# Masked 16-head cross-attention with output projection, residual and LayerNorm

A Trainium2 kernel in Tile, and a series of changes to it. Each change is traced through the code, then its result is given.

The kernel handles 64 query tiles of 128 rows under `tc.manual_schedule()`, in the order given by 30 rounds of `PERIOD` and then by `ORDER`. TensorE computes the query, key, value and output projections with hi/lo float32r splits, and `scores` fills four PSUM banks per tile. VectorE adds the mask bias and takes the negated row maximum in `maxima`, ScalarE runs `exps` with row sums, and GpSimd normalises `pbuf`. VectorE block transposes and DMAs regroup the weights into `PT` tiles for the value matmuls, and bank `po` then receives the projection before LayerNorm; the residual is added to it afterwards, or put in the bank beforehand by `resid`. Tile derives the waits from the tiles each instruction reads and writes, and reuses the slots of each tag.

## The reference

~~~python
import numpy as np
import jax
import jax.numpy as jnp
def _softmax(x, axis=-1):
    return jax.nn.softmax(x, axis=axis)
def _gelu(x):
    return jax.nn.gelu(x, approximate=True)
def _silu(x):
    return jax.nn.silu(x)
def _sigmoid(x):
    return jax.nn.sigmoid(x)
def _layernorm(x, axis=-1, eps=1e-05):
    m = jnp.mean(x, axis=axis, keepdims=True)
    v = jnp.var(x, axis=axis, keepdims=True)
    return (x - m) / jnp.sqrt(v + eps)
def _scatter_add(tgt, idx, src, axis=0):
    return tgt.at[idx].add(src)
def _segment_sum(src, seg, n):
    return jax.ops.segment_sum(src, seg, n)
kernel_name = 'mk_xattn_seq_d1_seqx_r2_da25b8'
def setup_inputs(seed: int=0):
    np.random.seed(seed)
    _w = jnp.asarray
    def _rec_inputs():
        import jax
        import jax.numpy as jnp
        _rk = jax.random.key(seed)
        x = -0.0002928 + 1 * jax.random.normal(jax.random.fold_in(_rk, 1), (4, 2048, 512), jnp.float32)
        _lenS = 2048 - jax.random.randint(jax.random.fold_in(_rk, 7), (4,), 0, max(1, 2048 // 4) + 1, jnp.int32)
        _lenS2 = 77 - jax.random.randint(jax.random.fold_in(_rk, 8), (4,), 0, max(1, 77 // 4) + 1, jnp.int32)
        _ctx_1024P = jax.random.normal(jax.random.fold_in(_rk, 11), (4, 16, 512), jnp.float32)
        _ctx_1024c = jax.random.dirichlet(jax.random.fold_in(_rk, 511), 0.3 * jnp.ones((16,), jnp.float32), (4, 77))
        _ctx_1024t = jnp.einsum('bsk,bkd->bsd', _ctx_1024c, _ctx_1024P)
        _ctx_1024t = _ctx_1024t * jax.lax.rsqrt(jnp.mean(jnp.square(_ctx_1024t)) + 1e-12) * 0.953939
        ctx_1024 = -1.39393e-06 + 0.999914 * (_ctx_1024t + 0.3 * jax.random.normal(jax.random.fold_in(_rk, 611), (4, 77, 512), jnp.float32))
        _validS = jnp.arange(2048)[None, :] < _lenS[:, None]
        _validS2 = jnp.arange(77)[None, :] < _lenS2[:, None]
        _causal = jnp.tril(jnp.ones((2048, 2048), dtype=bool))
        mask_BxSxS2_bk1 = jnp.broadcast_to(_validS2[:, None, :], (4, 2048, 77))
        return (x, ctx_1024, mask_BxSxS2_bk1)
    x, ctx_1024, mask_BxSxS2_bk1 = _rec_inputs()
    def _L0_xattn_setup():
        import jax, jax.numpy as jnp
        import numpy as np
        B, S, D, H = (2, 1024, 512, 16)
        HD = D // H
        EPS = 1e-05
        key = jax.random.key(seed)
        ks = jax.random.split(key, 9)
        q = jax.random.normal(ks[0], (B, S, D), dtype=jnp.float32)
        k = jax.random.normal(ks[1], (B, S, D), dtype=jnp.float32)
        v = jax.random.normal(ks[2], (B, S, D), dtype=jnp.float32)
        sc = 1.0 / np.sqrt(D)
        wq = jax.random.normal(ks[3], (D, D), dtype=jnp.float32) * sc
        wk = jax.random.normal(ks[4], (D, D), dtype=jnp.float32) * sc
        wv = jax.random.normal(ks[5], (D, D), dtype=jnp.float32) * sc
        wo = jax.random.normal(ks[6], (D, D), dtype=jnp.float32) * sc
        gamma = jnp.ones((D,), dtype=jnp.float32)
        beta = jnp.zeros((D,), dtype=jnp.float32)
        causal = ~jnp.tril(jnp.ones((S, S), dtype=bool))
        mask = jnp.broadcast_to(causal, (B, S, S))
        return {'q': q, 'k': k, 'v': v, 'wq': wq, 'wk': wk, 'wv': wv, 'wo': wo, 'gamma': gamma, 'beta': beta, 'mask': mask}
    _L0_xattn_all = _L0_xattn_setup()
    _L0_xattn_in = {k: v for k, v in _L0_xattn_all.items() if k in ('wq', 'wk', 'wv', 'wo', 'gamma', 'beta')}
    del _L0_xattn_all
    return {'x': x, 'ctx_1024': ctx_1024, 'mask_BxSxS2_bk1': mask_BxSxS2_bk1, 'L0_xattn_wq': _L0_xattn_in['wq'], 'L0_xattn_wk': _L0_xattn_in['wk'], 'L0_xattn_wv': _L0_xattn_in['wv'], 'L0_xattn_wo': _L0_xattn_in['wo'], 'L0_xattn_gamma': _L0_xattn_in['gamma'], 'L0_xattn_beta': _L0_xattn_in['beta']}
def reference(x, ctx_1024, mask_BxSxS2_bk1, L0_xattn_wq, L0_xattn_wk, L0_xattn_wv, L0_xattn_wo, L0_xattn_gamma, L0_xattn_beta):
    import jax
    import jax.numpy as jnp
    def _L0_xattn_ref(q, k, v, wq, wk, wv, wo, gamma, beta, mask):
        import jax, jax.numpy as jnp
        import numpy as np
        B, S, D, H = (2, 1024, 512, 16)
        HD = D // H
        EPS = 1e-05
        Bq, Lq, _ = q.shape
        Lk = k.shape[1]
        qs = (q @ wq).reshape(Bq, Lq, H, HD).transpose(0, 2, 1, 3)
        ks_ = (k @ wk).reshape(Bq, Lk, H, HD).transpose(0, 2, 1, 3)
        vs = (v @ wv).reshape(Bq, Lk, H, HD).transpose(0, 2, 1, 3)
        scores = jnp.einsum('bhqd,bhkd->bhqk', qs, ks_) / jnp.sqrt(jnp.float32(HD))
        scores = jnp.where(mask[:, None, :, :], -jnp.inf, scores)
        attn_w = jax.nn.softmax(scores, axis=-1)
        attn = jnp.einsum('bhqk,bhkd->bhqd', attn_w, vs)
        attn = attn.transpose(0, 2, 1, 3).reshape(Bq, Lq, H * HD)
        out = attn @ wo + q
        mu = jnp.mean(out, axis=-1, keepdims=True)
        var = jnp.mean((out - mu) ** 2, axis=-1, keepdims=True)
        return (out - mu) / jnp.sqrt(var + EPS) * gamma + beta
    x = _L0_xattn_ref(x, ctx_1024, ctx_1024, L0_xattn_wq, L0_xattn_wk, L0_xattn_wv, L0_xattn_wo, L0_xattn_gamma, L0_xattn_beta, mask_BxSxS2_bk1)
    return x
_drawn_inputs = setup_inputs
def setup_inputs(seed=0):
    import zlib
    import numpy as np
    out = dict(_drawn_inputs(seed))
    spreads = {'L0_xattn_gamma': (1.0, 0.2), 'L0_xattn_beta': (0.0, 0.1)}
    factors = {}
    for name, (base, spread) in spreads.items():
        noise = np.random.default_rng([zlib.crc32(name.encode()), seed]).standard_normal(out[name].shape)
        drawn = base * np.exp(spread * noise) if base else spread * noise
        out[name] = jnp.asarray(drawn.astype(out[name].dtype))
    for name, factor in factors.items():
        out[name] = (out[name] * factor).astype(out[name].dtype)
    return out
~~~

## The kernel

This version passes the check below.

~~~python
import contextlib
from contextlib import ExitStack
import concourse.bass as bass
import concourse.tile as tile
from concourse import mybir
from concourse._compat import with_exitstack
F32 = mybir.dt.float32
F32R = mybir.dt.float32r
BF16 = mybir.dt.bfloat16
U8 = mybir.dt.uint8
AF = mybir.ActivationFunctionType
ALU = mybir.AluOpType
AX = mybir.AxisListType
PSUM = bass.MemoryType.PSUM
P = 128
D = 512
H = 16
HD = 32
NK = 77
TAIL_K = 19
NK2 = NK + TAIL_K
NP = H // 2
PW = 160
GH = 4
NG = H // GH
HEADS = [GH * g + j for j in range(GH) for g in range(NG)]
NC_D = D // P
BLK = 256
GRP = 2 * BLK
MASKED = -3.38e38
EPS = 1.0e-5
WARM = 9
NPB = 3
KSCALE = 1.0 / HD**0.5
LATE = 48
CUT = 30
PERIOD = """
Q0:1 P.3:5 e1.1:4 T0.3:3 v:7 P.9:5 t0:4 P.11:5 P.8:5 f0:8 k1:7 T1.0:3 P.5:5 Q1:1 a.1:6 T1.2:3 g:-1 e0.2:3 x1:4
r1:4 b.1:6 b.0:6 n1:4 e0.3:3 T1.3:3 O1:6 T1.1:3 e0.0:3 q1:1 f1:7 t1:4 e1.0:3 O0:6 q0:1 P.7:4 e1.3:3 r0:3 w0:8
+1:6 n0:3 P.2:4 s1:6 i:-1 P.4:4 w1:7 S0:2 k0:7 +0:6 P.10:4 j:-1 e1.2:3 V:5 P.6:4 T0.1:2 P.1:4 T0.0:2 e0.1:2 x0:4
T0.2:2 S1:2 P.0:4 s0:6 a.0:5
"""
ORDER = """
f44 g31 Q58 a24.1 P25.8s b24.0 e53.1 t52 P25.3g e54.0 T54.3 v23 x53 Q59 P25.9s q58 e54.2 r53 w44 b24.1 n53
P25.5s T55.0 e54.3 P25.11s T55.2 O48 T55.1 k47 r54 q59 n54 e55.2 t53 S56 e55.0 +48 P26.0s f47 X49 T55.3 P26.2s
e55.1 T56.0 P26.11s O49 T56.2 P26.3s i31 t54 P26.1s P26.10g e55.3 P26.5s j31 T56.1 P26.9s S57 T56.3 e56.0 r55
s49 V25 n55 e56.1 T57.0 T57.3 Q61 k46 T57.2 P26.8g a25.0 y49 e56.2 P26.7g T57.1 u49 t55 a25.1 S58 e57.2 P26.6g
s48 P27.9s P27.8g Q62 w47 P27.10g T58.0 e56.3 P27.4s P27.3g b25.0 P27.7s P26.4g y48 e57.0 x52 P27.2g r56 T58.1
P27.0s n56 Q60 q61 e57.1 P27.5s T58.3 P27.6s b25.1 e58.3 q62 P27.11g T58.2 S59 u48 x55 e57.3 t56 Q63 P27.1g
e58.2 r57 T59.0 n57 T59.1 e59.0 q60 T59.2 V26 e59.1 f46 T59.3 t57 e58.1 O50 q63 P28.4g a26.0 w46 z48 a26.1
P28.8s P28.7g b26.0 e58.0 P28.10g P28.0s z49 S60 P28.3g b26.1 e59.2 P28.2g +50 O53 P28.6g x54 r58 T60.1 w49 n58
e59.3 w48 T60.3 P28.9s T60.0 e60.3 T60.2 S61 t58 e60.1 X51 x57 P28.11s r59 T61.2 n59 e60.0 V27 P28.1s T61.0
P28.5s T61.1 e61.2 +53 O51 t59 e60.2 T61.3 P29.3g P29.11s s50 x56 S62 P29.2s a27.0 r60 u50 s51 e61.1 P29.8s O52
T62.0 P29.6s u51 b27.0 a27.1 P29.10s e61.3 T62.1 P29.9s P29.0g y51 b27.1 n60 e61.0 V28 +52 T62.2 r61 S63 T62.3
P29.4g a28.0 t60 a28.1 n61 X55 e62.1 b28.0 O55 P29.5a s52 e62.2 t61 u52 X54 e62.3 P29.7g b28.1 P30.2s P30.3g z51
X57 P30.8s P29.1g P30.4a T63.2 P30.1s O54 y52 P30.6s e62.0 T63.3 P30.11s T63.0 P30.0s e63.3 y50 w51 O57 r62 z50
P30.10s P30.7a T63.1 n62 w50 s53 e63.0 s54 V29 x59 P30.9a P30.5g z52 e63.1 t62 u53 O56 a29.1 y53 U62.5g U62.9s
U62.10a h63.0 U62.8s s55 m63.0 e63.2 x58 b29.1 w52 V30 z53 a29.0 h63.1 w53 U62.3a y55 s57 m63.1 U62.4a X59 b29.0
u55 a30.1 t63 a30.0 O59 U62.0a x61 y57 U63.6g U63.4s U62.11a y54 U62.1s U63.1a b30.0 u54 U62.6s O58 +56 U63.11s
U63.9a U63.10g b30.1 U63.5a U63.7g x60 z55 U63.3g z54 w55 O61 U63.0s s56 u57 U63.2s +58 U63.8g U62.7s z57 U62.2s
s58 u56 O60 x63 w54 +61 u58 s59 s61 u59 W63 +60 u61 x62 s60 W62 c63 w57 y59 X63 c62 d63 u60 d62 O63 y61 y58 z61
y60 X62 y56 z60 O62 z58 w60 w61 z56 w58 s63 z59 s62 u63 w59 w56 y63 u62 y62 z63 z62 w63 w62
"""
@with_exitstack
def xattn_layernorm(
    ctx: ExitStack,
    tc: tile.TileContext,
    x: bass.AP,
    xT: bass.AP,
    xT0: bass.AP,
    ctxT: bass.AP,
    mask: bass.AP,
    wq: bass.AP,
    wk: bass.AP,
    wv: bass.AP,
    wo: bass.AP,
    gamma: bass.AP,
    beta: bass.AP,
    out: bass.AP,
):
    nc = tc.nc
    NB = mask.shape[0]
    TPB = mask.shape[2]
    NT = NB * TPB
    NBLK = NT // 2
    ctx.enter_context(tc.manual_schedule())
    const = ctx.enter_context(tc.tile_pool(name="const", bufs=1))
    sb = ctx.enter_context(tc.tile_pool(name="sb", bufs=2))
    ps = ctx.enter_context(tc.tile_pool(name="ps", bufs=8, space=PSUM))
    def bank(name):
        return ps.tile([P, 512], F32, tag="mm", name=name)
    const.tile([P, 96], F32, name="pad")
    wqh = const.tile([P, NC_D, D], F32R, name="wqh")
    wql = const.tile([P, NC_D, D], F32R, name="wql")
    woh = const.tile([P, NC_D, D], F32R, name="woh")
    wol = const.tile([P, NC_D, D], F32R, name="wol")
    kct = const.tile([P, NG, NB, NK2], F32, name="kct")
    vsb = const.tile([NK2, NB, D], F32, name="vsb")
    gam = const.tile([P, D], F32, name="gam")
    bet = const.tile([P, D], F32, name="bet")
    small = const.tile([P, 128], F32, name="small")
    ident = const.tile([P, D // 2], F32, name="ident")
    warm = ident.bitcast(BF16)
    ident = ident[:, :P]
    mhalf, mneg, gates, eps = small[:, 0:2], small[:, 2:4], small[:, 4:5], small[:, 6:8]
    pbuf = [const.tile([P, NP, PW], F32, name=f"pbuf{i}") for i in range(NPB)]
    vm = small[:NK2, 64:128].rearrange("p (a r) -> p a r", a=2)
    stage_a = sb.tile([P, 2, NC_D, D], F32, tag="PT", name="stage_a")
    stage_b = sb.tile([P, 2, NC_D, D], F32, tag="PT", name="stage_b")
    ctx_f = sb.tile([P, NC_D, NB, NK2], F32, tag="B", name="ctx_f")
    ctx_h = sb.tile([P, NC_D, NB, NK2], F32R, tag="B", name="ctx_h")
    wvh = [sb.tile([P, D], F32R, tag="o", bufs=8, name=f"wvh{c}") for c in range(NC_D)]
    wv2 = [sb.tile([P, 2, D], F32R, tag=t, name=f"wvl{t}") for t in ("AH", "AL")]
    wvl = [wv2[c // 2][:, c % 2] for c in range(NC_D)]
    ctx_2 = [sb.tile([P, 2, NB, NK2], F32R, tag=t, name=f"ctx_l{t}") for t in ("AH", "AL")]
    ctx_s = [[ctx_h[:, c], ctx_2[c // 2][:, c % 2]] for c in range(NC_D)]
    def wview(w, c):
        return w[c * P : (c + 1) * P, :]
    def split(hi, lo, src):
        nc.scalar.copy(hi, src)
        nc.vector.tensor_tensor(lo, src, hi.bitcast(F32), ALU.subtract)
    def keys_of(h):
        return slice(TAIL_K, NK2) if h % 2 == 0 else slice(0, NK)
    fx, gx, qd, qp, bat, pts = {}, {}, {}, {}, {}, {}
    scs, nmax, sums, bts, at, pas = {}, {}, {}, {}, {}, {}
    od, pos, mvs, rns, vd, ris = {}, {}, {}, {}, {}, {}
    def load_xT(g, c):
        fx[g, c] = sb.tile([P, 2, GRP], F32, tag="xtf", name=f"xtf_{g}_{c}")
        nc.sync.dma_start(fx[g, c], xT[g, :, c : c + 2])
    def cast_xT(g, c):
        if g not in gx:
            gx[g] = [sb.tile([P, NC_D, GRP], F32R, tag=t, name=f"{t}_{g}") for t in ("xth", "xtl")]
        nc.scalar.copy(gx[g][0][:, c : c + 2], fx[g, c])
    def split_xT(g, c):
        h, l = (a[:, c : c + 2] for a in gx[g])
        nc.gpsimd.tensor_tensor(l, fx.pop((g, c)), h.bitcast(F32), ALU.subtract)
    def q_rows(pq, m, g, rs):
        h, l = gx[g]
        n = 0
        for c in range(NC_D):
            for w, r in ((wqh, h), (wqh, l), (wql, h)):
                nc.tensor.matmul(pq, w[:, c, m * P : (m + 1) * P], r[:, c, rs], start=(n == 0), stop=(n == 11))
                n += 1
    def q_visit(g, m):
        if g not in qd:
            qd[g] = sb.tile([P, NG, GRP], F32, tag="q", name=f"q_{g}")
        pq = qp[g, m] = bank(f"pq_{g}_{m}")
        if g:
            q_rows(pq, m, g, slice(0, GRP))
        else:
            for i in range(2):
                q_rows(pq[:, i * BLK : (i + 1) * BLK], m + i, 0, slice(BLK, GRP))
    def q_evac(g, m):
        pq = qp.pop((g, m))
        if g:
            nc.vector.tensor_copy(qd[g][:, m, :], pq)
        else:
            nc.vector.tensor_copy(qd[0][:, m : m + 2, BLK:], pq.rearrange("p (m r) -> p m r", m=2))
    def keys_part(pks, m, cs):
        for c in cs:
            n = 0
            for w, i in ((woh, 0), (woh, 1), (wol, 0)):
                nc.tensor.matmul(
                    pks[m][:, : NB * (NK + 1)],
                    w[:, c, m * P : (m + 1) * P],
                    ctx_s[c][i][:, :, : NK + 1],
                    start=(c == 0 and n == 0),
                    stop=(c == NC_D - 1 and n == 2),
                )
                n += 1
    def keys_evac(pks, m):
        for i, eng in ((m, nc.scalar), (m + 1, nc.vector)):
            pk = pks[i][:, : NB * (NK + 1)].rearrange("p (b k) -> p b k", b=NB)[:, :, :NK]
            for dst, src in ((kct[:, i, :, TAIL_K:], pk), (kct[:, i, :, :TAIL_K], pk[:, :, NK - TAIL_K :])):
                if eng is nc.scalar:
                    eng.activation(dst, src, AF.Copy, scale=KSCALE)
                else:
                    eng.tensor_scalar(dst, src, KSCALE, None, ALU.mult)
    def value_rows():
        vi = sb.tile([NK2, 2, 32], F32, tag="o", bufs=8, name="vi")
        for q0 in range(0, NK2, 32):
            for a, (z0, z1) in enumerate(((NK, NK2), (NK - TAIL_K, NK))):
                nc.vector.memset(vi[q0 : q0 + 32, a], 1.0)
                lo, hi = max(z0, q0), min(z1, q0 + 32)
                if lo < hi:
                    nc.vector.memset(vi[q0 : q0 + 32, a, lo - q0 : hi - q0], 0.0)
        nc.vector.transpose(vm, vi)
    def values(b):
        pv = bank(f"pv_{b}")
        n = 0
        for c in range(NC_D):
            for i, v in ((0, wvh), (0, wvl), (1, wvh)):
                nc.tensor.matmul(pv[:NK2, :], ctx_s[c][i][:, b, :], v[c], start=(n == 0), stop=(n == 11))
                n += 1
        vd[b] = pv
    def values_evac(b):
        pv = vd.pop(b)[:NK2].rearrange("p (q a d) -> p q a d", a=2, d=HD)
        for a in range(2):
            nc.vector.tensor_scalar(
                vsb[:, b].rearrange("p (q a d) -> p q a d", a=2, d=HD)[:, :, a], pv[:, :, a], vm[:, a, 0:1], None, ALU.mult
            )
    def load_wv():
        for c in range(NC_D):
            nc.sync.dma_start(stage_b[:, 0, c], wview(wv, c))
            nc.gpsimd.dma_start(wvh[c], wview(wv, c))
    def gate(src):
        nc.gpsimd.tensor_copy(gates, src)
    def split_wv():
        for c in range(NC_D):
            nc.vector.tensor_tensor(wvl[c], stage_b[:, 0, c], wvh[c].bitcast(F32), ALU.subtract)
    def load_wo():
        for c in range(NC_D):
            nc.sync.dma_start(stage_b[:, 1, c], wview(wo, c))
        nc.gpsimd.dma_start(woh, wo.rearrange("(c p) e -> p c e", p=P))
        nc.sync.dma_start(gam, gamma.to_broadcast((P, D)))
        nc.sync.dma_start(bet, beta.to_broadcast((P, D)))
    def split_wo(c):
        nc.vector.tensor_tensor(wol[:, c], stage_b[:, 1, c], woh[:, c].bitcast(F32), ALU.subtract)
    def load_mask(b):
        m8 = sb.tile([P, TPB, NK2], U8, tag="m8", bufs=1, name=f"m8_{b}")
        nc.sync.dma_start(m8, mask[b])
        mb = sb.tile([P, TPB, NK2], BF16, tag="mb", name=f"mb_{b}")
        bat[b] = (mb, m8)
    def mask_bias(b, t0, n=4):
        mb, m8 = bat[b]
        ts = slice(t0, t0 + n)
        nc.vector.tensor_scalar(mb[:, ts], m8[:, ts], MASKED, None, ALU.mult)
    def scores(t):
        qs = qd[t // 4]
        rs = slice((t % 4) * P, (t % 4) * P + P)
        nmax[t] = sb.tile([P, H], F32, tag="nm", bufs=3, name=f"nm_{t}")
        sums[t] = sb.tile([P, H], F32, tag="sum", bufs=3, name=f"sum_{t}")
        sc = scs[t] = [bank(f"sc_{t}_{j}") for j in range(GH)]
        for g in range(NG):
            for j in range(GH):
                q = slice(HD * j, HD * (j + 1))
                nc.tensor.matmul(
                    sc[j][:, g * NK : (g + 1) * NK],
                    qs[q, g, rs],
                    kct[q, g, t // TPB, keys_of(j)],
                    start=True,
                    stop=True,
                )
    def maxima(t, lo, hi):
        pb = pbuf[t % NPB]
        mb = bat[t // TPB][0]
        nm = nmax[t]
        for h in HEADS[lo:hi]:
            g, j = divmod(h, GH)
            nc.vector.tensor_tensor_reduce(
                pb[:, h // 2, (h % 2) * NK : (h % 2 + 1) * NK],
                scs[t][j][:, g * NK : (g + 1) * NK],
                mb[:, t % TPB, keys_of(h)],
                -1.0,
                3.0e38,
                ALU.add,
                ALU.min,
                accum_out=nm[:, h : h + 1],
            )
    def exps(t, lo, hi):
        pb = pbuf[t % NPB]
        for h in HEADS[lo:hi]:
            nc.scalar.activation(
                pb[:, h // 2, (h % 2) * NK : (h % 2 + 1) * NK],
                pb[:, h // 2, (h % 2) * NK : (h % 2 + 1) * NK],
                AF.Exp,
                bias=nmax[t][:, h : h + 1],
                scale=-1.0,
                accum_out=sums[t][:, h : h + 1],
            )
    def recip(t):
        ris[t] = sb.tile([P, H], F32, tag="ri", bufs=3, name=f"ri_{t}")
        nc.vector.reciprocal(ris[t], sums[t])
    def normalise(t):
        pv = pbuf[t % NPB][:, :, : 2 * NK].rearrange("p q (a k) -> p q a k", a=2)
        rv = ris[t].rearrange("p (q a) -> p q a", a=2)[:, :, :, None]
        nc.gpsimd.tensor_tensor(pv, pv, rv.to_broadcast((P, NP, 2, NK)), ALU.mult)
    def half_view(ap, r):
        return ap.rearrange("p (g r a) -> p g r a", r=2, a=2)[:, :, r]
    def recip_half(t, r):
        if t not in ris:
            ris[t] = sb.tile([P, H], F32, tag="ri", bufs=3, name=f"ri_{t}")
        nc.vector.reciprocal(half_view(ris[t], r), half_view(sums[t], r))
    def normalise_half(t, r):
        pv = pbuf[t % NPB].rearrange("p (g r) w -> p g r w", r=2)[:, :, r, : 2 * NK]
        pv = pv.rearrange("p g (a k) -> p g a k", a=2)
        rv = half_view(ris[t], r)[:, :, :, None]
        nc.gpsimd.tensor_tensor(pv, pv, rv.to_broadcast((P, NG, 2, NK)), ALU.mult)
    def transp(t):
        b, tt = divmod(t, 2)
        if b not in bts:
            bts[b] = sb.tile([P, 5, 2 * NP * 32], F32, tag="B", name=f"B_{b}")
        if b < NBLK - 1:
            bt = bts[b].rearrange("p c (q t r) -> p c q t r", q=NP, t=2)[:, :, :, tt, :]
        else:
            bt = bts[b].rearrange("p c (t q r) -> p c q t r", q=NP, t=2)[:, :, :, tt, :]
        nc.vector.transpose(
            bt.rearrange("p c q r -> p q c r"),
            pbuf[t % NPB].rearrange("p q (c r) -> p q c r", c=5),
        )
    def regroup_part(b, n, queue, cols=slice(0, 2 * NP * 32)):
        if b not in pts:
            pts[b] = sb.tile([P, 4, 2, 2 * NP * 32], F32, tag="PT", name=f"PT_{b}")
        c, i = divmod(n, 4)
        bt = bts[b][32 * i : 32 * i + 32, :, cols]
        src = bt[:, 2:3].to_broadcast((32, 2, cols.stop - cols.start)) if c == 2 else bt[:, c : c + 4 : 3]
        queue.dma_start(pts[b][32 * c : 32 * c + 32, i, :, cols], src)
    def regroup_tile(t, n, queue):
        tt = t % 2
        regroup_part(t // 2, n, queue, slice(tt * NP * 32, (tt + 1) * NP * 32))
    def av(b):
        pt = pts[b].rearrange("p i a (q t r) -> p i a q t r", q=NP, t=2)
        for i in range(2):
            pas[b, i] = bank(f"pa_{b}_{i}")
        for g in range(NG):
            for j in range(GH):
                h = g * GH + j
                nc.tensor.matmul(
                    pas[b, g // 2][HD * j : HD * (j + 1), (g % 2) * BLK : (g % 2 + 1) * BLK],
                    vsb[:, 2 * b // TPB, HD * h : HD * (h + 1)],
                    pt[:NK2, :, h % 2, h // 2].rearrange("p i t r -> p t i r"),
                    start=True,
                    stop=True,
                )
    def av_tile(t):
        b, tt = divmod(t, 2)
        pt = pts[b].rearrange("p i a (t q r) -> p i a t q r", q=NP, t=2)
        pas[b, tt] = bank(f"pa_{b}_{tt}")
        for g in range(NG):
            for j in range(GH):
                h = g * GH + j
                nc.tensor.matmul(
                    pas[b, tt][HD * j : HD * (j + 1), g * P : (g + 1) * P],
                    vsb[:, t // TPB, HD * h : HD * (h + 1)],
                    pt[:NK2, :, h % 2, tt, h // 2],
                    start=True,
                    stop=True,
                )
    def at_part(b, k, i, by_tile):
        if by_tile:
            return at[b][k][:, :, i * P : (i + 1) * P], pas[b, i].rearrange("p (m r) -> p m r", m=NG)
        return at[b][k][:, 2 * i : 2 * i + 2], pas[b, i].rearrange("p (m r) -> p m r", m=2)
    def av_hi(b, i, by_tile=False):
        if b not in at:
            at[b] = [sb.tile([P, NG, BLK], F32R, tag=t, name=f"{t}_{b}") for t in ("AH", "AL")]
        nc.scalar.copy(*at_part(b, 0, i, by_tile))
    def av_lo(b, i, by_tile=False):
        hv, pv = at_part(b, 0, i, by_tile)
        nc.vector.tensor_tensor(at_part(b, 1, i, by_tile)[0], pv, hv.bitcast(F32), ALU.subtract)
    def load_x(t):
        od[t] = sb.tile([P, D], F32, tag="o", bufs=8, name=f"o_{t}")
        nc.sync.dma_start(od[t], x[t * P : (t + 1) * P, :])
    def resid(t):
        pos[t] = bank(f"po_{t}")
        nc.tensor.matmul(pos[t], ident, od[t], start=True, stop=False)
    def o_proj(t):
        b, tt = divmod(t, 2)
        rs = slice(tt * P, tt * P + P)
        ah, al = at[b]
        first = t not in pos
        if first:
            pos[t] = bank(f"po_{t}")
        for c in range(NC_D):
            for n, (a, w) in enumerate(((ah, woh), (ah, wol), (al, woh))):
                nc.tensor.matmul(
                    pos[t],
                    a[:, c, rs],
                    w[:, c, :],
                    start=(first and c == 0 and n == 0),
                    stop=(c == NC_D - 1 and n == 2),
                )
    def residual(t):
        nc.vector.tensor_tensor(od[t], pos.pop(t), od[t], ALU.add)
    def moments(t):
        b, tt = divmod(t, 2)
        st = sb.tile([P, 6], F32, tag="st", bufs=3, name=f"st_{t}")
        nc.vector.bn_stats(st, od[t])
        if b not in mvs:
            mvs[b] = sb.tile([P, 2, 2], F32, tag="mv", bufs=3, name=f"mv_{b}")
        nc.vector.bn_aggr(mvs[b][:, tt, :], st)
    def rsqrt(b):
        rn = rns[b] = sb.tile([P, 2, 2], F32, tag="rn", bufs=3, name=f"rn_{b}")
        mv = mvs[b]
        nc.gpsimd.tensor_tensor(rn[:, 0, :], mv[:, :, 1], eps, ALU.add)
        nc.gpsimd.tensor_tensor(rn[:, 0, :], rn[:, 0, :], mhalf, ALU.pow)
        nc.gpsimd.tensor_tensor(rn[:, 1, :], mv[:, :, 0], rn[:, 0, :], ALU.mult)
        nc.gpsimd.tensor_tensor(rn[:, 1, :], rn[:, 1, :], mneg, ALU.mult)
    def scale(t):
        o = od[t]
        tt = t % 2
        rn = rns[t // 2]
        nc.scalar.activation(o, o, AF.Identity, bias=rn[:, 1, tt : tt + 1], scale=rn[:, 0, tt : tt + 1])
    def affine(t):
        o = od[t]
        nc.gpsimd.tensor_tensor(o, o, gam, ALU.mult)
        nc.gpsimd.tensor_tensor(o, o, bet, ALU.add)
    def store(t):
        nc.sync.dma_start(out[t * P : (t + 1) * P, :], od.pop(t))
    def moments_one(t):
        st = sb.tile([P, 6], F32, tag="st", bufs=3, name=f"st_{t}")
        nc.vector.bn_stats(st, pos.get(t, od[t]))
        mvs[t, 1] = sb.tile([P, 4], F32, tag="mvt", bufs=64 - LATE, name=f"mvt_{t}")
        nc.vector.bn_aggr(mvs[t, 1][:, :2], st)
    def rsqrt_one(t):
        mv = mvs[t, 1]
        nc.gpsimd.tensor_tensor(mv[:, 2:3], mv[:, 1:2], eps[:, :1], ALU.add)
        nc.gpsimd.tensor_tensor(mv[:, 2:3], mv[:, 2:3], mhalf[:, :1], ALU.pow)
    def centre(t):
        nc.vector.scalar_tensor_tensor(od[t], pos.pop(t, od[t]), mvs[t, 1][:, 0:1], gam, ALU.subtract, ALU.mult)
    def finish(t):
        nc.vector.scalar_tensor_tensor(od[t], od[t], mvs[t, 1][:, 2:3], bet, ALU.mult, ALU.add)
    nc.vector.memset(warm, 0.0)
    nc.gpsimd.memset(mhalf, -0.5)
    nc.gpsimd.memset(mneg, -1.0)
    nc.gpsimd.memset(eps, EPS)
    for pb in pbuf:
        nc.gpsimd.memset(pb[:, :, 2 * NK :], 0.0)
    pw = bank("pw")
    for i in range(WARM):
        nc.tensor.matmul(pw, warm[:, :P], warm, start=True, stop=True)
    for c in range(0, NC_D, 2):
        fx[0, c] = sb.tile([P, 2, GRP], F32, tag="xtf", name=f"xtf_0_{c}")
    gx[0] = [sb.tile([P, NC_D, GRP], F32R, tag=t, name=f"{t}_0") for t in ("xth", "xtl")]
    qd[0] = sb.tile([P, NG, GRP], F32, tag="q", name="q_0")
    x0h, x0l = (a[:, :, :BLK] for a in gx[0])
    f0 = {c: fx[0, c].rearrange("p c r -> p (c r)").rearrange("p (h c r) -> p h c r", h=2, c=2) for c in (0, 2)}
    for c in range(0, NC_D, 2):
        nc.sync.dma_start(f0[c][:, 0], xT0[0, :, c : c + 2])
        nc.sync.dma_start(stage_a[:, 0, c], wview(wq, c))
        nc.sync.dma_start(stage_a[:, 0, c + 1], wview(wq, c + 1))
    for c in range(0, NC_D, 2):
        nc.sync.dma_start(ctx_f[:, c : c + 2], ctxT[:, c : c + 2])
    for c in range(NC_D):
        nc.sync.dma_start(stage_a[:, 1, c], wview(wk, c))
    load_mask(0)
    for c in range(0, NC_D, 2):
        nc.sync.dma_start(f0[c][:, 1], xT0[1, :, c : c + 2])
    value_rows()
    pq0 = [bank(f"pq_0_{m}") for m in range(NG)]
    for c in range(NC_D):
        split(x0h[:, c], x0l[:, c], f0[c // 2 * 2][:, 0, c % 2])
        split(wqh[:, c], wql[:, c], stage_a[:, 0, c])
        for m in range(NG):
            for n, (w, r) in enumerate(((wqh, x0h), (wqh, x0l), (wql, x0h))):
                nc.tensor.matmul(
                    pq0[m][:, :BLK],
                    w[:, c, m * P : (m + 1) * P],
                    r[:, c, :],
                    start=(c == 0 and n == 0),
                    stop=(c == NC_D - 1 and n == 2),
                )
    for c in range(NC_D):
        split(ctx_s[c][0], ctx_s[c][1], ctx_f[:, c])
        split(woh[:, c], wol[:, c], stage_a[:, 1, c])
    for m in range(0, NG, 2):
        nc.scalar.copy(qd[0][:, m, :BLK], pq0[m][:, :BLK])
        nc.vector.tensor_copy(qd[0][:, m + 1, :BLK], pq0[m + 1][:, :BLK])
    pks = [bank(f"pk_{m}") for m in range(NG)]
    for c in range(NC_D):
        for m in range(NG):
            keys_part(pks, m, (c,))
    for c in range(0, NC_D, 2):
        split(*(a[:, c : c + 2, BLK:] for a in gx[0]), f0[c][:, 1])
    q_visit(0, 0)
    mask_bias(0, 0, 1)
    gate(stage_a[:, 1, NC_D - 1, D - 1 :])
    load_wv()
    for m in range(0, NG, 2):
        keys_evac(pks, m)
    for c in range(0, NC_D, 2):
        fx[1, c] = stage_a[:, 0, c : c + 2]
        nc.sync.dma_start(fx[1, c], xT[1, :, c : c + 2])
    for c in range(0, NC_D, 2):
        load_xT(2, c)
    q_evac(0, 0)
    tile_ops = {
        "S": scores, "r": recip, "n": normalise, "t": transp, "W": av_tile, "x": load_x, "X": resid, "O": o_proj,
        "+": residual, "u": rsqrt_one, "y": centre, "z": finish, "k": scale, "f": affine, "w": store,
    }
    tile_parts = {"T": maxima, "e": exps}
    visits = {"Q": q_visit, "q": q_evac}
    inputs = {"g": load_xT, "i": cast_xT, "j": split_xT}
    q4, by = H // 4, {"s": nc.sync, "a": nc.scalar, "g": nc.gpsimd}
    def do(op, k, part=0, queue="s"):
        if op in tile_ops:
            tile_ops[op](k)
        elif op in tile_parts:
            tile_parts[op](k, q4 * part, q4 * part + q4)
        elif op == "s":
            (moments_one if k >= LATE else moments)(k)
        elif op in "hm":
            (recip_half if op == "h" else normalise_half)(k, part)
        elif op in visits:
            visits[op](*divmod(k, 4))
        elif op in inputs:
            inputs[op](k // 2, k % 2 * 2)
        elif op == "P":
            regroup_part(k, part, by[queue])
        elif op == "U":
            regroup_tile(k, part, by[queue])
        elif op == "V":
            av(k)
        elif op == "v":
            rsqrt(k)
        elif op in "ab":
            (av_hi if op == "a" else av_lo)(k, part)
        else:
            (av_hi if op == "c" else av_lo)(k // 2, k % 2, True)
    def idents():
        nc.gpsimd.memset(ident, 0.0)
        nc.gpsimd.affine_select(ident, ident, [[-1, P]], ALU.not_equal, 1.0, base=0, channel_multiplier=1)
    extra = {
        (2, "S1"): [(q_visit, 0, 2), (load_wo,), (idents,)],
        (3, "T0.3"): [(mask_bias, 0, 1, 3)],
        (3, "T1.1"): [(q_evac, 0, 2), (split_wv,)],
        (3, "S1"): [(values, 0), (values, 1)],
        (4, "T1.1"): [(values_evac, 0), (values_evac, 1), (split_wo, 0), (split_wo, 1)],
        (4, "S1"): [(values, 2), (values, 3)],
        (5, "T1.1"): [(values_evac, 2), (values_evac, 3), (split_wo, 2), (split_wo, 3)],
    }
    for m in range(1, NB):
        extra[TPB // 2 * m, "S0"] = [(load_mask, m)]
    for k in range(1, NT // 4):
        extra.setdefault((min(2 * k + 1, CUT - 1), "T1.1"), []).append((mask_bias, *divmod(4 * k, TPB)))
    first = {"Q": 4, "q": 4, "g": 6, "i": 2, "j": 2}
    for p in range(CUT):
        for word in PERIOD.split():
            name, lag = word.split(":")
            op, (i, part) = name[0], (name[1:] + ".").split(".")[:2]
            k = p - int(lag)
            if i:
                k = 2 * k + int(i)
            if k >= first.get(op, 0):
                do(op, k, int(part or 0))
            for f, *args in extra.get((p, name), ()):
                f(*args)
    for word in ORDER.split():
        op, (k, part) = word[0], (word[1:] + ".").split(".")[:2]
        queue = part[-1:] if part[-1:].isalpha() else ""
        do(op, int(k), int(part[: len(part) - len(queue)] or 0), queue or "s")
def kernel(
    x,
    ctx_1024,
    mask_BxSxS2_bk1,
    L0_xattn_wq,
    L0_xattn_wk,
    L0_xattn_wv,
    L0_xattn_wo,
    L0_xattn_gamma,
    L0_xattn_beta,
):
    import numpy as np
    import concourse.bacc as bacc
    from concourse.bass_utils import run_bass_kernel_spmd
    x = np.asarray(x)
    c = np.asarray(ctx_1024)
    mk = np.asarray(mask_BxSxS2_bk1)
    B, S, Dm = x.shape
    NKc = c.shape[1]
    N = B * S
    xf = np.ascontiguousarray(x.reshape(N, Dm))
    arrays = {
        "x": xf,
        "xT": np.ascontiguousarray(xf.reshape(N // GRP, GRP, Dm // P, P).transpose(0, 3, 2, 1)),
        "xT0": np.ascontiguousarray(xf[:GRP].reshape(2, BLK, Dm // P, P).transpose(0, 3, 2, 1)),
        "ctxT": np.ascontiguousarray(
            np.concatenate([c, c[:, NK - TAIL_K :]], 1).reshape(B, NK2, Dm // P, P).transpose(3, 2, 0, 1)
        ),
        "mask": np.ascontiguousarray(
            np.concatenate([mk[..., NK - TAIL_K :], mk], 2).reshape(B, S // P, P, NK2).transpose(0, 2, 1, 3)
        ),
        "wq": np.ascontiguousarray(L0_xattn_wq),
        "wk": np.ascontiguousarray(L0_xattn_wk),
        "wv": np.ascontiguousarray(L0_xattn_wv),
        "wo": np.ascontiguousarray(L0_xattn_wo),
        "gamma": np.ascontiguousarray(L0_xattn_gamma).reshape(1, Dm),
        "beta": np.ascontiguousarray(L0_xattn_beta).reshape(1, Dm),
    }
    nc = bacc.Bacc("TRN2", target_bir_lowering=False, num_devices=1, dynamic_dma_scratch_size=8192)
    args = [
        nc.dram_tensor(n, a.shape, mybir.dt.from_np(a.dtype), kind="ExternalInput").ap() for n, a in arrays.items()
    ]
    o = nc.dram_tensor("out", (N, Dm), F32, kind="ExternalOutput").ap()
    with tile.TileContext(nc, schedule_with_timeline_sim=True) as tc:
        xattn_layernorm(tc, *args, o)
    r = run_bass_kernel_spmd(nc, [arrays], core_ids=[0])
    return r.results[0]["out"].reshape(B, S, Dm)
~~~

## The check

Each version is built for the chip and then run in the instruction-level simulator with its race detector on. The run must end, and the outputs must be finite and agree with the reference within bounds. A version can fail by a data race (a PSUM bank conflict among them), a semaphore race, a deadlock, NaN or inf, wrong values, a read of memory that it has not written, or a refusal by the build. The simulator fills memory that was never written with NaN and refuses most reads of bytes that still belong to an earlier tile. Tile gives a tile its slot at its first write; tiles of one tag take their slots in the order in which the code first writes them, while other ready work may be reordered; a deadlock over slots is found when the kernel is built.

## Change 1, to the kernel above

~~~diff
--- before.py
+++ after.py
@@ -27,7 +27,7 @@
 NC_D = D // P
 BLK = 256
 GRP = 2 * BLK
-MASKED = -3.38e38
+MASKED = -3.0e38
 EPS = 1.0e-5
 WARM = 9
 NPB = 3
@@ -224,7 +224,7 @@
     def mask_bias(b, t0, n=4):
         mb, m8 = bat[b]
         ts = slice(t0, t0 + n)
-        nc.vector.tensor_scalar(mb[:, ts], m8[:, ts], MASKED, None, ALU.mult)
+        nc.vector.tensor_scalar(mb[:, ts], m8[:, ts], MASKED, 10.0, ALU.mult, ALU.mult)
     def scores(t):
         qs = qd[t // 4]
         rs = slice((t % 4) * P, (t % 4) * P + P)
~~~

The change sets `MASKED` to -3.0e38 and has `mask_bias` multiply the product by a further 10.0, so a masked key's bias in `mb` is formed beyond the finite fp32 range. Two things are to be checked: whether every query row keeps an unmasked key so that `nmax` stays finite, and whether masked entries of `pbuf` pass from `maxima` through `exps` as exact zeros.

`_lenS2` is drawn from 58 to 77, and `mask_BxSxS2_bk1` is true for keys below it. The reference gives those keys -inf, so at least 58 of 77 keys in every row are masked; a draw of 77 would make the reference itself NaN. `maxima` scales each sum by -1.0 and reduces with `ALU.min` from 3.0e38. A masked entry turns into +inf and loses to that start, so `nmax` is finite.

A masked byte is 1. The first multiply gives -3.0e38 and the second asks for -3.0e39, past the largest finite fp32 of about 3.4e38, so `mb` receives -inf. `mask_bias(0, 0, 1)` stores it for tile 0. The first `maxima` reads `mb[:, t % TPB, keys_of(h)]`, 77 columns of which at least 58 are infinite, before any score reaches `pbuf`.

On the chip `exps` would still give zeros, since the Trainium skill's ScalarE LUT page lists exp of -Inf as 0. The check, however, counts an inf as failure, and this operand of `maxima` is full of them.

Verdict: it produces NaN or inf.

Result: the version produced NaN or inf.

~~~text
NonfiniteError: mb_0_128 has 9472 nonfinite elements, 96.1038961038961%
~~~

## Change 2, to the kernel above

~~~diff
--- before.py
+++ after.py
@@ -30,6 +30,7 @@
 MASKED = -3.38e38
 EPS = 1.0e-5
 WARM = 9
+SR = 64
 NPB = 3
 KSCALE = 1.0 / HD**0.5
 LATE = 48
@@ -232,15 +233,16 @@
         sums[t] = sb.tile([P, H], F32, tag="sum", bufs=3, name=f"sum_{t}")
         sc = scs[t] = [bank(f"sc_{t}_{j}") for j in range(GH)]
         for g in range(NG):
-            for j in range(GH):
-                q = slice(HD * j, HD * (j + 1))
-                nc.tensor.matmul(
-                    sc[j][:, g * NK : (g + 1) * NK],
-                    qs[q, g, rs],
-                    kct[q, g, t // TPB, keys_of(j)],
-                    start=True,
-                    stop=True,
-                )
+            for r0 in range(0, P, SR):
+                for j in range(GH):
+                    q = slice(HD * j, HD * (j + 1))
+                    nc.tensor.matmul(
+                        sc[j][r0 : r0 + SR, g * NK : (g + 1) * NK],
+                        qs[q, g, rs.start + r0 : rs.start + r0 + SR],
+                        kct[q, g, t // TPB, keys_of(j)],
+                        start=True,
+                        stop=True,
+                    )
     def maxima(t, lo, hi):
         pb = pbuf[t % NPB]
         mb = bat[t // TPB][0]
~~~

The change splits each matmul in `scores` into two of `SR` = 64 query rows, each writing its own partition range of bank `sc[j]`. Two things are to be checked: whether a 32-row by 64-column matmul with output starting at partition `r0` is a legal array placement, and whether repeated `start=True` matmuls into `sc[j]` leave all earlier scores intact without a bank collision.

Each new matmul takes `qs[q, g, ...]` with 32 partitions starting at 32j and 64 columns, and writes 64 partitions starting at `r0`, which is 0 or 64. The Trainium skill's TensorE page takes the tile row from the operands' start and the tile column from the output's start, each at 0, 32, 64 or 96, and selects the array in strips of 32. One row strip with two column strips at 0 or 64 is legal. The query slice moves by `r0` too, so both halves keep their own rows.

For each `g` the two halves write columns 77g to 77g + 77 of `sc[j]`, 308 columns in all, inside one 512-column bank. `start=True` clears written-bits over the bank and the two quadrants written, and leaves data alone, as the PSUM page states. Every region is written once with `stop=True` and nothing accumulates onto it, so earlier scores stay.

Row strip j writes only bank `sc[j]`, so different row tiles never share a bank, and the two halves touch disjoint quadrants. `maxima` finds all 128 partitions filled.

Verdict: it passes the check.

Result: the version passed the check.

## Change 3, to the kernel above

~~~diff
--- before.py
+++ after.py
@@ -27,7 +27,7 @@
 NC_D = D // P
 BLK = 256
 GRP = 2 * BLK
-MASKED = -3.38e38
+MASKED = -3.0e38
 EPS = 1.0e-5
 WARM = 9
 NPB = 3
@@ -217,14 +217,20 @@
     def split_wo(c):
         nc.vector.tensor_tensor(wol[:, c], stage_b[:, 1, c], woh[:, c].bitcast(F32), ALU.subtract)
     def load_mask(b):
-        m8 = sb.tile([P, TPB, NK2], U8, tag="m8", bufs=1, name=f"m8_{b}")
+        m8 = sb.tile([P, TPB, NK], U8, tag="m8", bufs=1, name=f"m8_{b}")
         nc.sync.dma_start(m8, mask[b])
         mb = sb.tile([P, TPB, NK2], BF16, tag="mb", name=f"mb_{b}")
-        bat[b] = (mb, m8)
-    def mask_bias(b, t0, n=4):
-        mb, m8 = bat[b]
-        ts = slice(t0, t0 + n)
-        nc.vector.tensor_scalar(mb[:, ts], m8[:, ts], MASKED, None, ALU.mult)
+        nz = sb.tile([P, TPB], F32, tag="nz", name=f"nz_{b}")
+        bat[b] = (mb, nz, m8)
+    def mask_bias(b, ts=slice(0, TPB)):
+        mb, nz, m8 = bat[b]
+        nc.vector.tensor_scalar(mb[:, ts, TAIL_K:], m8[:, ts], MASKED, None, ALU.mult)
+        nc.vector.tensor_copy(mb[:, ts, :TAIL_K], mb[:, ts, NK:])
+    def mask_nan(b):
+        mb, nz, m8 = bat[b]
+        nc.vector.tensor_reduce(nz, m8, AX.X, ALU.min)
+        nc.vector.tensor_scalar(nz, nz, 3.0e38, 10.0, ALU.mult, ALU.mult)
+        nc.vector.tensor_scalar(nz, nz, 0.0, EPS, ALU.mult, ALU.add)
     def scores(t):
         qs = qd[t // 4]
         rs = slice((t % 4) * P, (t % 4) * P + P)
@@ -403,7 +409,8 @@
         nc.vector.bn_aggr(mvs[t, 1][:, :2], st)
     def rsqrt_one(t):
         mv = mvs[t, 1]
-        nc.gpsimd.tensor_tensor(mv[:, 2:3], mv[:, 1:2], eps[:, :1], ALU.add)
+        k = t % TPB
+        nc.gpsimd.tensor_tensor(mv[:, 2:3], mv[:, 1:2], bat[t // TPB][1][:, k : k + 1], ALU.add)
         nc.gpsimd.tensor_tensor(mv[:, 2:3], mv[:, 2:3], mhalf[:, :1], ALU.pow)
     def centre(t):
         nc.vector.scalar_tensor_tensor(od[t], pos.pop(t, od[t]), mvs[t, 1][:, 0:1], gam, ALU.subtract, ALU.mult)
@@ -412,7 +419,6 @@
     nc.vector.memset(warm, 0.0)
     nc.gpsimd.memset(mhalf, -0.5)
     nc.gpsimd.memset(mneg, -1.0)
-    nc.gpsimd.memset(eps, EPS)
     for pb in pbuf:
         nc.gpsimd.memset(pb[:, :, 2 * NK :], 0.0)
     pw = bank("pw")
@@ -462,7 +468,7 @@
     for c in range(0, NC_D, 2):
         split(*(a[:, c : c + 2, BLK:] for a in gx[0]), f0[c][:, 1])
     q_visit(0, 0)
-    mask_bias(0, 0, 1)
+    mask_bias(0, slice(0, 1))
     gate(stage_a[:, 1, NC_D - 1, D - 1 :])
     load_wv()
     for m in range(0, NG, 2):
@@ -511,17 +517,19 @@
         nc.gpsimd.affine_select(ident, ident, [[-1, P]], ALU.not_equal, 1.0, base=0, channel_multiplier=1)
     extra = {
         (2, "S1"): [(q_visit, 0, 2), (load_wo,), (idents,)],
-        (3, "T0.3"): [(mask_bias, 0, 1, 3)],
-        (3, "T1.1"): [(q_evac, 0, 2), (split_wv,)],
+        (3, "T0.3"): [(mask_bias, 0, slice(1, 2))],
+        (3, "T1.1"): [(q_evac, 0, 2), (split_wv,), (mask_bias, 0, slice(2, TPB))],
         (3, "S1"): [(values, 0), (values, 1)],
         (4, "T1.1"): [(values_evac, 0), (values_evac, 1), (split_wo, 0), (split_wo, 1)],
         (4, "S1"): [(values, 2), (values, 3)],
-        (5, "T1.1"): [(values_evac, 2), (values_evac, 3), (split_wo, 2), (split_wo, 3)],
+        (5, "T1.1"): [(values_evac, 2), (values_evac, 3), (split_wo, 2), (split_wo, 3), (mask_nan, 0)],
     }
+    half = TPB // 2
     for m in range(1, NB):
-        extra[TPB // 2 * m, "S0"] = [(load_mask, m)]
-    for k in range(1, NT // 4):
-        extra.setdefault((min(2 * k + 1, CUT - 1), "T1.1"), []).append((mask_bias, *divmod(4 * k, TPB)))
+        p = 2 + m * half
+        extra[p - 3, "S0"] = [(load_mask, m)]
+        extra[p - 2, "T1.1"] = [(mask_bias, m, slice(0, half))]
+        extra[p - 1, "T1.1"] = [(mask_bias, m, slice(half, TPB)), (mask_nan, m)]
     first = {"Q": 4, "q": 4, "g": 6, "i": 2, "j": 2}
     for p in range(CUT):
         for word in PERIOD.split():
@@ -566,9 +574,7 @@
         "ctxT": np.ascontiguousarray(
             np.concatenate([c, c[:, NK - TAIL_K :]], 1).reshape(B, NK2, Dm // P, P).transpose(3, 2, 0, 1)
         ),
-        "mask": np.ascontiguousarray(
-            np.concatenate([mk[..., NK - TAIL_K :], mk], 2).reshape(B, S // P, P, NK2).transpose(0, 2, 1, 3)
-        ),
+        "mask": np.ascontiguousarray(mk.reshape(B, S // P, P, NKc).transpose(0, 2, 1, 3)),
         "wq": np.ascontiguousarray(L0_xattn_wq),
         "wk": np.ascontiguousarray(L0_xattn_wk),
         "wv": np.ascontiguousarray(L0_xattn_wv),
~~~

The change loads an untailed mask, rebuilds the tail in `mask_bias`, adds `mask_nan` to fill `nz` for `rsqrt_one`, and removes the `eps` memset. Two things are to be checked: whether `mask_bias` and `mask_nan` finish with the single `m8` slot, and `mb` is filled, before `load_mask` and `maxima` need them, and whether every reader of an epsilon, `rsqrt` included, reads written memory.

`mask_nan(0)` is the last reader of batch 0's `m8`, in period 5, and `load_mask(1)` refills the slot in period 7. For m = 1 the bias is written in periods 8 and 9, with `mask_nan(1)` in 9. Tile 16, the first of that batch, meets `maxima` in period 10. Batches 2 and 3 repeat this 8 and 16 periods later. In batch 0, slice 1:2 follows `T0.3` and slice 2:16 follows `T1.1` in period 3, ahead of tile 2's `T0.1`. Columns 77:96 of `mb` hold the last 19 keys, so the tail copy is right.

`rsqrt_one` now reads `nz` from `bat[t // TPB][1]`, and `mask_nan(3)` fills batch 3's in period 25, before `ORDER` starts. `rsqrt` is not edited: its first add still takes `eps`, which is `small[:, 6:8]`. The remaining writers of `small` cover columns 0:2, 2:4, 4 and 64:128.

`v:7` issues `rsqrt(0)` in period 7, and its add reads two columns of `small` that nothing has written. A chip would find no defined epsilon there either.

Verdict: it reads memory that it has not written, or goes out of bounds.

Result: the version read memory that it had not written, or went out of bounds.

~~~text
RuntimeError: Attempt to read data for sbuf tensor small_75 (id: 14) accessed memory that's uninitialized
~~~
